# A change to a kernel

A Trainium2 kernel in Tile for eight cores. Each change is traced through the code before it is run; then its result is given, and at the end why.

## The inputs

From the reference program:

~~~python
kernel_name = 'mk_macaron_d1_jaxref_r8_fc5962'
_drawn_inputs = setup_float32
def setup_float32(seed: int=0):
    np.random.seed(seed)
    _w = jnp.asarray
    def _L0_attn_setup():
        import jax, jax.numpy as jnp
        import numpy as np
        B, S, D, H = (2, 256, 128, 16)
        HD = D // H
        MAX_BIAS = 8.0
        def _alibi_bias(T, Sk, dtype):
            slopes = (2.0 ** (-MAX_BIAS / H)) ** jnp.arange(1, H + 1, dtype=dtype)
            qpos = jnp.arange(T)[:, None]
            kpos = jnp.arange(Sk)[None, :]
            rel = -jnp.abs(kpos - qpos).astype(dtype)
            return slopes[:, None, None] * rel[None]
        key = jax.random.key(0)
        ks = jax.random.split(key, 5)
        sc = 1.0 / np.sqrt(D)
        return {'x': jax.random.normal(ks[0], (B, S, D), jnp.float32), 'Wq': jax.random.normal(ks[1], (D, D), jnp.float32) * sc, 'bq': jnp.zeros((D,), jnp.float32), 'Wk': jax.random.normal(ks[2], (D, D), jnp.float32) * sc, 'bk': jnp.zeros((D,), jnp.float32), 'Wv': jax.random.normal(ks[3], (D, D), jnp.float32) * sc, 'bv': jnp.zeros((D,), jnp.float32), 'Wo': jax.random.normal(ks[4], (D, D), jnp.float32) * sc, 'bo': jnp.zeros((D,), jnp.float32)}
    _L0_attn_in = _L0_attn_setup()
    def _L0_ffn_setup():
        import jax, jax.numpy as jnp
        import numpy as np
        B, T, D, E, TOP_K = (4, 512, 128, 8, 2)
        CAPACITY_FACTOR = 1.5
        key = jax.random.key(0)
        k1, k2, k3 = jax.random.split(key, 3)
        x = jax.random.normal(k1, (B, T, D), dtype=jnp.float32)
        Wr = jax.random.normal(k2, (E, D), dtype=jnp.float32) * 0.02
        We = jax.random.normal(k3, (E, D, D), dtype=jnp.float32) * 0.02
        return {'x': x, 'Wr': Wr, 'We': We}
    _L0_ffn_in = _L0_ffn_setup()
    _d = {'L0_attn_x': _L0_attn_in['x'], 'L0_attn_Wq': _L0_attn_in['Wq'], 'L0_attn_bq': _L0_attn_in['bq'], 'L0_attn_Wk': _L0_attn_in['Wk'], 'L0_attn_bk': _L0_attn_in['bk'], 'L0_attn_Wv': _L0_attn_in['Wv'], 'L0_attn_bv': _L0_attn_in['bv'], 'L0_attn_Wo': _L0_attn_in['Wo'], 'L0_attn_bo': _L0_attn_in['bo'], 'L0_ffn_Wr': _L0_ffn_in['Wr'], 'L0_ffn_We': _L0_ffn_in['We']}
    _x0 = _d['L0_attn_x']
    _d['L0_attn_x'] = jax.random.normal(jax.random.fold_in(jax.random.key(0), 1), (16, 512, 128), dtype=_x0.dtype)
    del _x0
    return _d
def setup_float32(seed=0):
    import zlib
    import numpy as np
    out = dict(_drawn_inputs(seed))
    spreads = {'L0_attn_bq': (0.0, 0.333),
     'L0_attn_bk': (0.0, 0.8),
     'L0_attn_bv': (0.0, 0.1),
     'L0_attn_bo': (0.0, 0.1)}
    factors = {}
    for name, (base, spread) in spreads.items():
        noise = np.random.default_rng([zlib.crc32(name.encode()), seed]).standard_normal(out[name].shape)
        drawn = base * np.exp(spread * noise) if base else spread * noise
        out[name] = jnp.asarray(drawn.astype(out[name].dtype))
    for name, factor in factors.items():
        out[name] = (out[name] * factor).astype(out[name].dtype)
    return out
def setup_inputs():
    return {k: jnp.asarray(v).astype(jnp.bfloat16) for k, v in setup_float32(0).items()}
~~~

## The kernel

This version passes the check below. Lines that stand in the diff are not repeated here, as marked.

~~~python
import ml_dtypes
import numpy as np
import concourse.bass as bass
from concourse import mybir
F32 = mybir.dt.float32
BF16 = mybir.dt.bfloat16
ALU = mybir.AluOpType
ACTF = mybir.ActivationFunctionType
P = 128
NT = 4
NB = 2
E = 8
H = 16
HD = 8
CAP = 193.0
EPS = 1e-5
def input_shard_spec():
    return {"L0_attn_x": (("core_a", "core_b", "hbm"), None, None)}
def _consts():
# ... lines 20 to 26 stand in the diff
    w = np.exp(slopes[None, None, :] * (kl - 64 - 128 * dl))
    w[w < 1.2e-38] = 0.0
    winv = np.exp(-slopes[None, :] * (np.arange(P, dtype=np.float64)[:, None] - 64))
    qmask = (np.arange(P)[:, None] % 32 // HD == np.arange(4)[None, :])
    cf = np.concatenate([w.reshape(P, NT * H), winv, qmask], axis=1).astype(np.float32)
    return cb, cf
def bcast(ap, dim, n):
# ... lines 34 to 39 stand in the diff
    out = outs[0]
# ... lines 41 to 285 stand in the diff
~~~

## The check

Each version is built for the chip and then run in the instruction-level simulator with its race detector on. The run must end, and the outputs must be finite and agree with the reference within bounds. A version can fail by a data race, a semaphore race, a deadlock, NaN or inf, wrong values, a read of memory that it has not written, or a refusal by the build. The simulator fills memory that was never written with NaN and refuses most reads of bytes that still belong to an earlier tile. Tile gives a tile its slot at its first write; tiles of one tag take their slots in the order in which the code first writes them, while other ready work may be reordered; a deadlock over slots is found when the kernel is built.

## Change 1, to the kernel above

~~~diff
--- before.py
+++ after.py
@@ -20,7 +20,8 @@
     ident = np.eye(P, dtype=np.float32)
     tri = np.triu(np.ones((P, P), np.float32), 1)
     ones = np.ones((P, P), np.float32)
-    cb = np.concatenate([ident, tri, ones], axis=1).astype(ml_dtypes.bfloat16)
+    cen = ident - 1.0 / P
+    cb = np.concatenate([ident, tri, ones, cen], axis=1).astype(ml_dtypes.bfloat16)
     slopes = (2.0 ** (-8.0 / H)) ** np.arange(1, H + 1, dtype=np.float64)
     kl = np.arange(P, dtype=np.float64)[:, None, None]
     dl = np.arange(NT, dtype=np.float64)[None, :, None]
@@ -34,6 +35,104 @@
     shape = list(ap.shape)
     ap = ap.unsqueeze(dim)
     return ap.to_broadcast(shape[:dim] + [n] + shape[dim:])
+class Plan:
+    LAT = {"PE": 110, "ACT": 140, "DVE": 130, "POOL": 90, "DMA": 0}
+    def __init__(self):
+        self.ops = []
+        self.writer = {}
+        self.readers = {}
+        self.psum = {}
+    def op(self, eng, cost, fn, r=(), w=(), mode=0, boost=0, at=0):
+        o = dict(
+            id=len(self.ops), eng=eng, cost=cost, fn=fn, deps=set(), succ=[], mode=mode,
+            boost=boost, at=at, ps_new=[], ps_use=[],
+        )
+        for k in r:
+            if k in self.writer:
+                o["deps"].add(self.writer[k])
+            self.readers.setdefault(k, set()).add(o["id"])
+        for k in w:
+            if k in self.writer:
+                o["deps"].add(self.writer[k])
+            o["deps"] |= self.readers.pop(k, set())
+            self.writer[k] = o["id"]
+        o["deps"].discard(o["id"])
+        for k in list(r) + list(w):
+            p = k[0] if isinstance(k, tuple) else k
+            if p in self.psum:
+                if not self.psum[p]["users"]:
+                    o["ps_new"].append(p)
+                if o["id"] not in self.psum[p]["users"]:
+                    self.psum[p]["users"].append(o["id"])
+                    o["ps_use"].append(p)
+        self.ops.append(o)
+        return o
+    def bank(self, name, cls):
+        self.psum[name] = dict(cls=cls, users=[], slot=None)
+    def schedule(self, slots):
+        ops = self.ops
+        for o in ops:
+            for d in o["deps"]:
+                ops[d]["succ"].append(o["id"])
+        for o in reversed(ops):
+            o["rank"] = o["cost"] + o["boost"] + max(
+                (self.LAT[o["eng"]] + ops[q]["rank"] for q in o["succ"]), default=0
+            )
+        free = {c: {n: 0 for n in range(k)} for c, k in slots.items()}
+        left = {p: len(v["users"]) for p, v in self.psum.items()}
+        pend = {p: 0 for p in self.psum}
+        ndep = [len(o["deps"]) for o in ops]
+        ready_at = [o["at"] for o in ops]
+        clock = {"PE": 0, "ACT": 0, "DVE": 0, "POOL": 0, "DMA": 0}
+        mode = 0
+        avail = [o["id"] for o in ops if not o["deps"]]
+        order = []
+        while len(order) < len(ops):
+            best = None
+            for n in avail:
+                o = ops[n]
+                t = max(ready_at[n], clock[o["eng"]] if o["eng"] != "DMA" else 0)
+                ok = True
+                for p in o["ps_new"]:
+                    fr = free[self.psum[p]["cls"]]
+                    if not fr:
+                        ok = False
+                        break
+                    t = max(t, min(fr.values()))
+                if not ok:
+                    continue
+                key = (t, -o["rank"], n)
+                if best is None or key < best[0]:
+                    best = (key, n)
+            assert best is not None, "plan is stuck"
+            t0 = best[0][0]
+            n = best[1]
+            o = ops[n]
+            avail.remove(n)
+            for p in o["ps_new"]:
+                fr = free[self.psum[p]["cls"]]
+                slot = min(fr, key=lambda z: (fr[z], z))
+                del fr[slot]
+                self.psum[p]["slot"] = slot
+            cost = o["cost"]
+            if o["eng"] == "PE" and o["mode"] != mode:
+                mode = o["mode"]
+                cost += 108
+            end = t0 + cost
+            clock[o["eng"]] = end
+            o["start"], o["end"] = t0, end
+            for p in o["ps_use"]:
+                left[p] -= 1
+                pend[p] = max(pend[p], end + self.LAT[o["eng"]])
+                if left[p] == 0:
+                    free[self.psum[p]["cls"]][self.psum[p]["slot"]] = pend[p]
+            for q in o["succ"]:
+                ready_at[q] = max(ready_at[q], end + self.LAT[o["eng"]])
+                ndep[q] -= 1
+                if ndep[q] == 0:
+                    avail.append(q)
+            order.append(n)
+        return sorted(order, key=lambda n: (ops[n]["start"], order.index(n)))
 def kernel(tc, ins, outs):
     nc = tc.nc
     x_in = ins["L0_attn_x"]
@@ -41,245 +140,409 @@
     cb_np, cf_np = _consts()
     cb_d = nc.inline_tensor(cb_np, name="cb_d")
     cf_d = nc.inline_tensor(cf_np, name="cf_d")
+    pl = Plan()
+    op = pl.op
     with (
         tc.sbuf_pool(name="const", bufs=1) as cp,
         tc.sbuf_pool(name="keep", bufs=1) as kp,
-        tc.sbuf_pool(name="work", bufs=3) as wk,
-        tc.sbuf_pool(name="pt", bufs=6) as ptp,
-        tc.psum_pool(name="ps_s", bufs=2) as ps_s,
-        tc.psum_pool(name="ps_av", bufs=1) as ps_av,
-        tc.psum_pool(name="ps_m", bufs=3) as ps_m,
+        tc.sbuf_pool(name="pt", bufs=14) as ptp,
+        tc.psum_pool(name="ps", bufs=1) as psp,
     ):
         x_sb = [kp.tile([P, NB, P], BF16, name=f"x{i}") for i in range(NT)]
         xv = x_in[:, :, :].rearrange("b (i p) d -> i p b d", p=P)
-        cb = cp.tile([P, 3 * P], BF16, name="cb")
+        cb = cp.tile([P, 4 * P], BF16, name="cb")
         cf = cp.tile([P, NT * H + H + 4], F32, name="cf")
         wr = cp.tile([P, E], BF16, name="wr")
         we = cp.tile([P, E, P], BF16, name="we")
+        wrc = cp.tile([P, E], BF16, name="wrc")
+        wec = cp.tile([P, E, P], BF16, name="wec")
         wq = cp.tile([P, P], BF16, name="wq")
         wk_ = cp.tile([P, P], BF16, name="wk_")
         wv = cp.tile([P, P], BF16, name="wv")
         wo = cp.tile([P, P], BF16, name="wo")
         bq = cp.tile([P, 1], BF16, name="bq")
         bv = cp.tile([P, 1], BF16, name="bv")
-        bo = cp.tile([P, P], BF16, name="bo")
+        bo = cp.tile([1, P], BF16, name="bo")
         nc.sync.dma_start(x_sb[0][:], xv[0])
         nc.scalar.dma_start(cb[:], cb_d[:, :])
-        nc.gpsimd.dma_start(we[:], ins["L0_ffn_We"][:, :, :].rearrange("e d f -> d e f"))
-        nc.sync.dma_start(wr[:], ins["L0_ffn_Wr"][:, :].rearrange("e d -> d e"))
-        nc.scalar.dma_start(cf[:], cf_d[:, :])
+        nc.sync.dma_start(we[:], ins["L0_ffn_We"][:, :, :].rearrange("e d f -> d e f"))
+        nc.scalar.dma_start(wr[:], ins["L0_ffn_Wr"][:, :].rearrange("e d -> d e"))
         nc.sync.dma_start(x_sb[1][:], xv[1])
         nc.sync.dma_start(wq[:], ins["L0_attn_Wq"][:, :])
-        nc.scalar.dma_start(wk_[:], ins["L0_attn_Wk"][:, :])
+        nc.sync.dma_start(wk_[:], ins["L0_attn_Wk"][:, :])
+        nc.sync.dma_start(bq[:], ins["L0_attn_bq"][:].unsqueeze(1))
+        nc.sync.dma_start(cf[:], cf_d[:, :])
         nc.sync.dma_start(wv[:], ins["L0_attn_Wv"][:, :])
-        nc.sync.dma_start(bq[:], ins["L0_attn_bq"][:].unsqueeze(1))
         nc.sync.dma_start(x_sb[2][:], xv[2])
         nc.sync.dma_start(x_sb[3][:], xv[3])
         nc.sync.dma_start(wo[:], ins["L0_attn_Wo"][:, :])
         nc.sync.dma_start(bv[:], ins["L0_attn_bv"][:].unsqueeze(1))
-        nc.sync.dma_start(bo[:], ins["L0_attn_bo"][:].unsqueeze(0).to_broadcast([P, P]))
+        nc.sync.dma_start(bo[:], ins["L0_attn_bo"][:].unsqueeze(0))
         ident = cb[:, 0:P]
         tri = cb[:, P : 2 * P]
         ones = cb[:, 2 * P : 3 * P]
+        cen = cb[:, 3 * P : 4 * P]
         wtab = cf[:, 0 : NT * H].rearrange("p (t h) -> p t h", h=H)
-        winv = cf[:, NT * H : NT * H + H]
         qmask = cf[:, NT * H + H :]
         mhalf = cp.tile([P, NB], F32, name="mhalf")
-        nc.gpsimd.memset(mhalf[:], -0.5)
         bqf = cp.tile([P, 1], F32, name="bqf")
-        nc.gpsimd.tensor_copy(bqf[:], bq[:])
-        bvb = cp.tile([P, P], BF16, name="bvb")
-        nc.gpsimd.tensor_copy(bvb[:], bv[:].to_broadcast([P, P]))
+        bop = cp.tile([1, P], BF16, name="bop")
+        warm = cp.tile([P, 1], F32, name="warm")
         vp = [
             [kp.tile([P, NT - j, H, 10], BF16, name=f"vp{b}_{j}") for j in range(NT)]
             for b in range(NB)
         ]
+        kt = [kp.tile([P, NB, P], BF16, name=f"kt{i}") for i in range(NT)]
+        qm = [kp.tile([P, 4, NB, P], BF16, name=f"qm{i}") for i in range(NT)]
+        x1 = [kp.tile([P, NB, P], BF16, name=f"x1_{i}") for i in range(NT)]
+        x2 = [kp.tile([P, NB, P], BF16, name=f"x2_{i}") for i in range(NT)]
+        mine = [kp.tile([P, NB, P], BF16, name=f"mine{i}") for i in range(NT)]
+        sends = [(0, 0, 2), (1, 0, 2), (2, 0, 2), (3, 0, 1), (3, 1, 2)]
+        every = [
+            kp.tile([P, 8, (b1 - b0) * P], BF16, name=f"every{n}")
+            for n, (i, b0, b1) in enumerate(sends)
+        ]
+        T = {}
+        def sb(name, shape, dt):
+            T[name] = kp.tile(shape, dt, name=name)
+            return T[name]
+        def ps(name, cls, shape, dt):
+            pl.bank(name, cls)
+            def get():
+                if name not in T:
+                    tag = f"{cls}{pl.psum[name]['slot']}"
+                    T[name] = psp.tile(shape, dt, name=name, tag=tag)
+                return T[name]
+            return get
+        def PE(cost, fn, r, w, **kw):
+            op("PE", cost, fn, r, w, **kw)
+        def ACT(cost, fn, r, w, **kw):
+            op("ACT", cost, fn, r, w, **kw)
+        def DVE(cost, fn, r, w, **kw):
+            op("DVE", cost, fn, r, w, **kw)
+        def POOL(cost, fn, r, w, **kw):
+            op("POOL", cost, fn, r, w, **kw)
+        def loaded(at, *keys):
+            op("DMA", 0, lambda: None, (), keys, at=at)
+        loaded(0, "x0")
+        loaded(400, "cb")
+        loaded(700, "wr")
+        loaded(1700, "we")
+        loaded(2200, "x1s")
+        loaded(2800, "wq", "wk")
+        loaded(3000, "bq")
+        loaded(3300, "cf")
+        loaded(3600, "wv")
+        loaded(4300, "x2s")
+        loaded(4700, "x3s")
+        loaded(5200, "wo", "bv", "bo")
+        xkey = ["x0", "x1s", "x2s", "x3s"]
+        POOL(60, lambda: nc.gpsimd.memset(mhalf[:], -0.5), [], ["mhalf"], boost=9000)
+        g = ps("wrp", "m", [P, E], F32)
+        PE(60, lambda g=g: nc.tensor.matmul(g()[:], cen, wr[:], start=True, stop=True),
+           ["cb", "wr"], ["wrp"])
+        DVE(85, lambda g=g: nc.vector.tensor_copy(wrc[:], g()[:]), ["wrp"], ["wrc"])
+        for hf in range(2):
+            g = ps(f"wep{hf}", "m", [P, 4, P], F32)
+            sl = slice(4 * hf, 4 * hf + 4)
+            PE(250, lambda g=g, sl=sl: nc.tensor.matmul(
+                g()[:], cen, we[:, sl, :], start=True, stop=True), ["cb", "we"], [f"wep{hf}"])
+            ACT(478, lambda g=g, sl=sl: nc.scalar.copy(wec[:, sl, :], g()[:]),
+                [f"wep{hf}"], [f"wec{hf}"])
+        POOL(124, lambda: nc.gpsimd.tensor_copy(bqf[:], bq[:]), ["bq"], ["bqf"])
         for j in range(NT):
             for b in range(NB):
-                nc.gpsimd.memset(vp[b][j][:, :, :, 9:10], 1.0)
-                nc.gpsimd.tensor_copy(
-                    vp[b][j][:, :, :, 8:9], wtab[:, 0 : NT - j, :].unsqueeze(3)
-                )
-        bo_bc = cp.tile([P, P], F32, name="bo_bc")
-        kt = [kp.tile([P, NB, P], BF16, name=f"kt{i}") for i in range(NT)]
-        qm = [[kp.tile([P, 4, P], BF16, name=f"qm{b}_{i}") for i in range(NT)] for b in range(NB)]
-        x1b = [kp.tile([P, NB, P], F32, name=f"x1b{i}") for i in range(NT)]
-        x2 = [kp.tile([P, NB, P], F32, name=f"x2_{i}") for i in range(NT)]
-        mine = kp.tile([P, NT, NB, P], BF16, name="mine")
-        sels = {}
-        def layernorm_T(xin, tagp):
-            st = wk.tile([P, NB, 6], F32, name="st")
-            mv = wk.tile([P, NB, 2], F32, name="mv")
-            for b in range(NB):
-                nc.vector.bn_stats(st[:, b, :], xin[:, b, :])
-            for b in range(NB):
-                nc.vector.bn_aggr(mv[:, b, :], st[:, b, :])
-            rs = wk.tile([P, NB], F32, name="rs")
-            nc.gpsimd.tensor_scalar(rs[:], mv[:, :, 1], EPS, None, ALU.add)
-            nc.gpsimd.tensor_tensor(rs[:], rs[:], mhalf[:], ALU.pow)
-            xn = wk.tile([P, NB, P], BF16, name="xn")
-            for b in range(NB):
-                nc.vector.tensor_scalar(
-                    xn[:, b, :], xin[:, b, :], mv[:, b, 0:1], rs[:, b : b + 1],
-                    ALU.subtract, ALU.mult,
-                )
-            tp = ps_m.tile([P, NB, P], BF16, name="tp", tag="m")
-            for b in range(NB):
-                nc.tensor.transpose(tp[:, b, :], xn[:, b, :], ident)
-            xt = wk.tile([P, NB, P], BF16, name="xt" + tagp)
-            nc.vector.tensor_copy(xt[:], tp[:])
+                n = (NT - j) * 71
+                POOL(n, lambda j=j, b=b: nc.gpsimd.memset(vp[b][j][:, :, :, 9:10], 1.0),
+                     [], [f"vp{b}{j}c"])
+                POOL(n, lambda j=j, b=b: nc.gpsimd.tensor_copy(
+                    vp[b][j][:, :, :, 8:9], wtab[:, 0 : NT - j, :].unsqueeze(3)),
+                    ["cf"], [f"vp{b}{j}c"])
+        g = ps("bops", "m", [1, P], F32)
+        def f_bop(g=g):
+            nc.tensor.matmul(g()[:], bv[:], wo[:], start=True, stop=False)
+            nc.tensor.matmul(g()[:], ident[0:1, 0:1], bo[:], start=False, stop=True)
+        PE(120, f_bop, ["bv", "wo", "bo", "cb"], ["bops"])
+        ACT(160, lambda g=g: nc.scalar.copy(bop[:], g()[:]), ["bops"], ["bop"])
+        def stats(t, x, xk, bs):
+            n = len(bs)
+            st = sb(f"{t}st", [P, n, 6], F32)
+            mv = sb(f"{t}mv", [P, n, 2], F32)
+            ve = sb(f"{t}ve", [P, n], F32)
+            rs = sb(f"{t}rs", [P, n], F32)
+            for a, b in enumerate(bs):
+                DVE(202, lambda a=a, b=b: nc.vector.bn_stats(st[:, a, :], x[:, b, :]),
+                    [xk(b)], [f"{t}st{a}"])
+            for a, b in enumerate(bs):
+                DVE(75, lambda a=a: nc.vector.bn_aggr(mv[:, a, :], st[:, a, :]),
+                    [f"{t}st{a}"], [f"{t}mv{a}"])
+            mvk = [f"{t}mv{a}" for a in range(n)]
+            DVE(70, lambda: nc.vector.tensor_scalar(ve[:], mv[:, :, 1], EPS, None, ALU.add),
+                mvk, [f"{t}ve"])
+            POOL(664, lambda: nc.gpsimd.tensor_tensor(rs[:], ve[:], mhalf[:, 0:n], ALU.pow),
+                 [f"{t}ve", "mhalf"], [f"{t}rs"])
+            return mv, rs
+        def transposed(t, src, srck, bs, eng):
+            n = len(bs)
+            g = ps(f"{t}tp", "m", [P, n, P], BF16)
+            xt = sb(f"{t}xt", [P, n, P], BF16)
+            for a, b in enumerate(bs):
+                PE(70, lambda a=a, b=b: nc.tensor.transpose(g()[:, a, :], src[:, b, :], ident),
+                   [srck(b), "cb"], [(f"{t}tp", a)])
+            tk = [(f"{t}tp", a) for a in range(n)]
+            if eng == "ACT":
+                ACT(51 + 107 * n, lambda: nc.scalar.copy(xt[:], g()[:]), tk, [f"{t}xt"])
+            else:
+                DVE(66 + 67 * n, lambda: nc.vector.tensor_copy(xt[:], g()[:]), tk, [f"{t}xt"])
             return xt
-        def moe(key, i, xin, xout):
-            xt = layernorm_T(xin, "m")
-            lg = ps_m.tile([P, NB, E], F32, name="lg", tag="m")
-            for b in range(NB):
-                nc.tensor.matmul(lg[:, b, :], xt[:, b, :], wr[:], start=True, stop=True)
-            m8 = wk.tile([P, NB, 8], F32, name="m8")
-            for b in range(NB):
-                nc.vector.max(m8[:, b, :], lg[:, b, :])
-            sel = kp.tile([P, NB, E], BF16, name=f"sel{key}{i}")
-            sels[key, i] = sel
-            nc.vector.tensor_tensor(
-                sel[:], lg[:], m8[:, :, 1:2].to_broadcast([P, NB, E]), ALU.is_ge
-            )
-            dl = wk.tile([P, NB, E], F32, name="dl")
-            nc.vector.tensor_tensor(
-                dl[:], lg[:], m8[:, :, 0:1].to_broadcast([P, NB, E]), ALU.subtract
-            )
-            pos = ps_m.tile([P, NB, E], F32, name="pos", tag="m")
-            for j in range(i + 1):
-                nc.tensor.matmul(
-                    pos[:], tri if j == i else ones, sels[key, j][:],
-                    start=(j == 0), stop=(j == i),
-                )
-            ex = wk.tile([P, NB, E], F32, name="ex")
-            nc.scalar.activation(ex[:], dl[:], ACTF.Exp)
-            es = wk.tile([P, NB, E], F32, name="es")
-            nc.vector.tensor_tensor(es[:], ex[:], sel[:], ALU.mult)
-            den = wk.tile([P, NB], F32, name="den")
-            nc.vector.tensor_reduce(den[:], es[:], axis=mybir.AxisListType.X, op=ALU.add)
-            rd = wk.tile([P, NB], F32, name="rd")
-            nc.vector.reciprocal(rd[:], den[:])
-            gk = wk.tile([P, NB, E], F32, name="gk")
-            nc.vector.scalar_tensor_tensor(gk[:], pos[:], CAP, es[:], ALU.is_lt, ALU.mult)
-            g = wk.tile([P, NB, E], F32, name="g")
-            nc.vector.scalar_tensor_tensor(
-                g[:], gk[:], 0.5, rd[:].unsqueeze(2).to_broadcast([P, NB, E]),
-                ALU.mult, ALU.mult,
-            )
-            yg = wk.tile([P, E, NB, P], BF16, name="yg")
-            for b in range(NB):
+        def moe(key, i, bs, x, xk, xo, xok, eng_t, eng_o, act_e):
+            t = f"{key}{i}{bs[0]}"
+            n = len(bs)
+            mv, rs = stats(t, x, xk, bs)
+            xt = transposed(t, x, xk, bs, eng_t)
+            lg = ps(f"{t}lg", "m", [P, n, E], F32)
+            def f_lg():
+                for a in range(n):
+                    nc.tensor.matmul(lg()[:, a, :], xt[:, a, :], wrc[:], start=True, stop=True)
+            PE(60 * n, f_lg, [f"{t}xt", "wrc"], [f"{t}lg"])
+            m8 = sb(f"{t}m8", [P, n, 8], F32)
+            for a in range(n):
+                DVE(73, lambda a=a: nc.vector.max(m8[:, a, :], lg()[:, a, :]),
+                    [f"{t}lg"], [f"{t}m8{a}"])
+            m8k = [f"{t}m8{a}" for a in range(n)]
+            sel = sb(f"{t}sel", [P, n, E], BF16)
+            DVE(85, lambda: nc.vector.tensor_tensor(
+                sel[:], lg()[:], m8[:, :, 1:2].to_broadcast([P, n, E]), ALU.is_ge),
+                m8k + [f"{t}lg"], [f"{t}sel"])
+            mid = sb(f"{t}mid", [P, n], F32)
+            DVE(70, lambda: nc.vector.tensor_tensor(mid[:], m8[:, :, 0], m8[:, :, 1], ALU.add),
+                m8k, [f"{t}mid"])
+            dd = sb(f"{t}dd", [P, n, E], F32)
+            DVE(85, lambda: nc.vector.scalar_tensor_tensor(
+                dd[:], mid[:].unsqueeze(2).to_broadcast([P, n, E]), -0.5, lg()[:],
+                ALU.mult, ALU.add), [f"{t}mid", f"{t}lg"], [f"{t}dd"])
+            rsb = rs[:].unsqueeze(2).to_broadcast([P, n, E])
+            dr = sb(f"{t}dr", [P, n, E], F32)
+            DVE(85, lambda: nc.vector.tensor_tensor(dr[:], dd[:], rsb, ALU.mult),
+                [f"{t}dd", f"{t}rs"], [f"{t}dr"])
+            th = sb(f"{t}th", [P, n, E], F32)
+            ACT(107, lambda: nc.scalar.activation(th[:], dr[:], ACTF.Tanh), [f"{t}dr"], [f"{t}th"])
+            pos = ps(f"{t}pos", "m", [P, n, E], F32)
+            prev = []
+            for j in range(i):
+                both = T[f"{key}{j}0sel"]
+                prev.append((both[:, bs[0] : bs[0] + n, :], f"{key}{j}0sel"))
+            def f_pos():
+                for m, (ap, _) in enumerate(prev):
+                    nc.tensor.matmul(pos()[:], ones, ap, start=(m == 0), stop=False)
+                nc.tensor.matmul(pos()[:], tri, sel[:], start=(not prev), stop=True)
+            PE(50 * (i + 1), f_pos, [f"{t}sel", "cb"] + [k for _, k in prev], [f"{t}pos", f"{t}posd"])
+            gs = sb(f"{t}gs", [P, n, E], F32)
+            DVE(85, lambda: nc.vector.scalar_tensor_tensor(
+                gs[:], pos()[:], CAP, sel[:], ALU.is_lt, ALU.mult),
+                [f"{t}pos", f"{t}sel"], [f"{t}gs"])
+            gr = sb(f"{t}gr", [P, n, E], F32)
+            DVE(85, lambda: nc.vector.scalar_tensor_tensor(
+                gr[:], gs[:], 0.25, rsb, ALU.mult, ALU.mult), [f"{t}gs", f"{t}rs"], [f"{t}gr"])
+            gt = sb(f"{t}g", [P, n, E], F32)
+            DVE(85, lambda: nc.vector.scalar_tensor_tensor(
+                gt[:], th[:], 1.0, gr[:], ALU.add, ALU.mult), [f"{t}th", f"{t}gr"], [f"{t}g"])
+            yg = sb(f"{t}yg", [P, E, n, P], BF16)
+            ygk = []
+            for a in range(n):
                 for hf in range(2):
-                    y = ps_m.tile([P, 4, P], F32, name="y", tag="m")
-                    nc.tensor.matmul(
-                        y[:], xt[:, b, :], we[:, 4 * hf : 4 * hf + 4, :], start=True, stop=True
-                    )
-                    nc.vector.tensor_tensor(
-                        yg[:, 4 * hf : 4 * hf + 4, b, :], y[:],
-                        g[:, b, 4 * hf : 4 * hf + 4].unsqueeze(2).to_broadcast([P, 4, P]),
-                        ALU.mult,
-                    )
-            mo = ps_m.tile([P, NB, P], F32, name="mo", tag="m")
-            for e in range(E):
-                nc.tensor.matmul(
-                    mo[:], ident, yg[:, e, :, :], start=(e == 0), stop=(e == E - 1)
-                )
-            nc.vector.tensor_tensor(xout, xin[:], mo[:], ALU.add)
-        def qkv(i, x1):
-            xt = layernorm_T(x1, "a")
-            nc.gpsimd.tensor_tensor(
-                x1b[i][:], x1[:], bo_bc[:].unsqueeze(1).to_broadcast([P, NB, P]), ALU.add
-            )
-            qk = ps_m.tile([P, 2, NB, P], F32, name="qk", tag="m")
-            nc.tensor.matmul(qk[:, 0], wq[:], xt[:], start=True, stop=True)
-            nc.tensor.matmul(qk[:, 1], wk_[:], xt[:], start=True, stop=True)
-            nc.vector.tensor_copy(kt[i][:], qk[:, 1])
-            for b in range(NB):
-                nc.vector.scalar_tensor_tensor(
-                    qm[b][i][:], qk[:, 0, b, :].unsqueeze(1).to_broadcast([P, 4, P]),
-                    bqf[:], qmask.unsqueeze(2).to_broadcast([P, 4, P]), ALU.add, ALU.mult,
-                )
-            v = ps_m.tile([P, NB, P], F32, name="v", tag="m")
-            for b in range(NB):
-                nc.tensor.matmul(v[:, b, :], xt[:, b, :], wv[:], start=True, stop=True)
-            for b in range(NB):
-                nd = NT - i
-                vb = v[:, b, :].rearrange("p (h d) -> p h d", d=HD)
-                nc.vector.tensor_tensor(
+                    yk = f"{t}y{a}{hf}"
+                    y = ps(yk, "m", [P, 4, P], F32)
+                    PE(230, lambda a=a, hf=hf, y=y: nc.tensor.matmul(
+                        y()[:], xt[:, a, :], wec[:, 4 * hf : 4 * hf + 4, :],
+                        start=True, stop=True), [f"{t}xt", f"wec{hf}", f"{t}posd"], [yk])
+                    na = act_e if hf == 1 else 0
+                    if na < 4:
+                        nd = 4 - na
+                        k = f"{t}yg{a}{hf}d"
+                        ygk.append(k)
+                        DVE(69 + 133 * nd, lambda a=a, hf=hf, y=y, nd=nd: nc.vector.tensor_tensor(
+                            yg[:, 4 * hf : 4 * hf + nd, a, :], y()[:, 0:nd, :],
+                            gt[:, a, 4 * hf : 4 * hf + nd].unsqueeze(2).to_broadcast([P, nd, P]),
+                            ALU.mult), [f"{t}g", yk], [k])
+                    for q in range(4 - na, 4):
+                        k = f"{t}yg{a}{hf}{q}"
+                        ygk.append(k)
+                        e = 4 * hf + q
+                        ACT(251, lambda a=a, e=e, q=q, y=y: nc.scalar.activation(
+                            yg[:, e, a, :], y()[:, q, :], ACTF.Copy, scale=gt[:, a, e : e + 1]),
+                            [f"{t}g", yk], [k])
+            mo = ps(f"{t}mo", "m", [P, n, P], F32)
+            b0 = bs[0]
+            def f_mo():
+                nc.tensor.matmul(mo()[:], ident, x[:, b0 : b0 + n, :], start=True, stop=False)
+                for e in range(E):
+                    nc.tensor.matmul(mo()[:], ident, yg[:, e, :, :], start=False, stop=(e == E - 1))
+            PE((30 + 55 * n) * 9, f_mo, ygk + [xk(b) for b in bs] + ["cb"], [f"{t}mo"])
+            okeys = [xok(b) for b in bs]
+            if eng_o == "ACT":
+                ACT(51 + 107 * n, lambda: nc.scalar.copy(xo[:, b0 : b0 + n, :], mo()[:]),
+                    [f"{t}mo"], okeys)
+            else:
+                DVE(69 + 133 * n, lambda: nc.vector.tensor_copy(xo[:, b0 : b0 + n, :], mo()[:]),
+                    [f"{t}mo"], okeys)
+        def qkv(i, bs, eng_t, eng_k, qeng):
+            t = f"q{i}{bs[0]}"
+            n = len(bs)
+            b0 = bs[0]
+            x = x1[i]
+            xk = lambda b: f"x1_{i}{b}"
+            mv, rs = stats(t, x, xk, bs)
+            xn = sb(f"{t}xn", [P, NB, P], BF16)
+            for a, b in enumerate(bs):
+                DVE(223, lambda a=a, b=b: nc.vector.tensor_scalar(
+                    xn[:, b, :], x[:, b, :], mv[:, a, 0:1], rs[:, a : a + 1],
+                    ALU.subtract, ALU.mult), [xk(b), f"{t}mv{a}", f"{t}rs"], [f"{t}xn{b}"])
+            xt = transposed(t, xn, lambda b: f"{t}xn{b}", bs, eng_t)
+            qp = ps(f"{t}qk", "m", [P, 2, n, P], F32)
+            PE(30 + 55 * n, lambda: nc.tensor.matmul(qp()[:, 0], wq[:], xt[:], start=True, stop=True),
+               [f"{t}xt", "wq"], [(f"{t}qk", 0)])
+            PE(30 + 55 * n, lambda: nc.tensor.matmul(qp()[:, 1], wk_[:], xt[:], start=True, stop=True),
+               [f"{t}xt", "wk"], [(f"{t}qk", 1)])
+            kk = [f"kt{i}{b}" for b in bs]
+            if eng_k == "ACT":
+                ACT(51 + 107 * n, lambda: nc.scalar.copy(kt[i][:, b0 : b0 + n, :], qp()[:, 1]),
+                    [(f"{t}qk", 1)], kk)
+            else:
+                DVE(69 + 133 * n, lambda: nc.vector.tensor_copy(kt[i][:, b0 : b0 + n, :], qp()[:, 1]),
+                    [(f"{t}qk", 1)], kk)
+            if qeng == "DVE":
+                for a, b in enumerate(bs):
+                    DVE(663, lambda a=a, b=b: nc.vector.scalar_tensor_tensor(
+                        qm[i][:, :, b, :], qp()[:, 0, a, :].unsqueeze(1).to_broadcast([P, 4, P]),
+                        bqf[:], qmask.unsqueeze(2).to_broadcast([P, 4, P]), ALU.add, ALU.mult),
+                        [(f"{t}qk", 0), "bqf", "cf"], [f"qm{i}{b}{c}" for c in range(4)])
+            else:
+                qs = sb(f"{t}qs", [P, n, P], BF16)
+                ACT(144 + 107 * n, lambda: nc.scalar.activation(
+                    qs[:], qp()[:, 0], ACTF.Identity, bias=bqf[:]),
+                    [(f"{t}qk", 0), "bqf"], [f"{t}qs"])
+                for c in range(4):
+                    POOL(100 + 130 * n, lambda c=c: nc.gpsimd.tensor_scalar(
+                        qm[i][:, c, b0 : b0 + n, :], qs[:], qmask[:, c : c + 1], None, ALU.mult),
+                        [f"{t}qs", "cf"], [f"qm{i}{b}{c}" for b in bs])
+            vps = ps(f"{t}v", "m", [P, n, P], F32)
+            for a in range(n):
+                PE(70, lambda a=a: nc.tensor.matmul(
+                    vps()[:, a, :], xt[:, a, :], wv[:], start=True, stop=True),
+                    [f"{t}xt", "wv"], [(f"{t}v", a)])
+            nd = NT - i
+            for a, b in enumerate(bs):
+                DVE(69 + 133 * nd, lambda a=a, b=b: nc.vector.tensor_tensor(
                     vp[b][i][:, :, :, 0:8],
-                    vb.unsqueeze(1).to_broadcast([P, nd, H, HD]),
-                    wtab[:, 0:nd, :].unsqueeze(3).to_broadcast([P, nd, H, HD]),
-                    ALU.mult,
-                )
-        def attn(i, b):
-            av = ps_av.tile([P, H, 10], F32, name="av")
-            n = 0
-            for j in range(i + 1):
-                for hf in range(2):
-                    s = ps_s.tile([P, 2, 4, P], F32, name="s")
+                    vps()[:, a, :].rearrange("p (h d) -> p h d", d=HD).unsqueeze(1)
+                    .to_broadcast([P, nd, H, HD]),
+                    wtab[:, 0:nd, :].unsqueeze(3).to_broadcast([P, nd, H, HD]), ALU.mult),
+                    [(f"{t}v", a), "cf"], [f"vp{b}{i}"])
+        def attn(i, b, eng_e):
+            t = f"t{i}{b}"
+            av = ps(f"{t}av", "av", [P, H, 10], F32)
+            steps = [(j, hf) for j in range(i + 1) for hf in range(2)]
+            for m, (j, hf) in enumerate(steps):
+                sk = f"{t}s{j}{hf}"
+                s = ps(sk, "s", [P, 2, 4, P], F32)
+                def f_s(j=j, hf=hf, s=s):
                     for g2 in range(2):
                         r = 32 * (2 * hf + g2)
                         nc.tensor.matmul(
-                            s[:, g2], kt[j][r : r + 32, b, :], qm[b][i][r : r + 32, :, :],
+                            s()[:, g2], kt[j][r : r + 32, b, :], qm[i][r : r + 32, :, b, :],
                             start=True, stop=True,
                         )
+                PE(440, f_s, [f"kt{j}{b}"] + [f"qm{i}{b}{c}" for c in range(4)], [sk], mode=1)
+                pk = f"{t}p{j}{hf}"
+                def f_e(s=s, pk=pk):
                     pt = ptp.tile([P, 8, P], BF16, name="pt")
+                    T[pk] = pt
                     nc.scalar.activation(
-                        pt[:], s[:].rearrange("p a c q -> p (a c) q"), ACTF.Exp,
+                        pt[:], s()[:].rearrange("p a c q -> p (a c) q"), ACTF.Exp,
                         scale=float(HD) ** -0.5,
                     )
-                    if j == i:
-                        nc.gpsimd.affine_select(
-                            out=pt[:], in_=pt[:], pattern=[[0, 8], [1, P]],
-                            compare_op=ALU.is_ge, fill=0.0, base=0, channel_multiplier=-1,
-                        )
+                ACT(904, f_e, [sk], [pk])
+                if j == i:
+                    POOL(1100, lambda pk=pk: nc.gpsimd.affine_select(
+                        out=T[pk][:], in_=T[pk][:], pattern=[[0, 8], [1, P]],
+                        compare_op=ALU.is_ge, fill=0.0, base=0, channel_multiplier=-1),
+                        [pk], [pk])
+                def f_av(m=m, j=j, hf=hf, pk=pk):
                     for hh in range(8):
                         h = 8 * hf + hh
                         nc.tensor.matmul(
-                            av[:, h, :], pt[:, hh, :], vp[b][j][:, i - j, h, :],
-                            start=(n == 0), stop=(n == 16 * (i + 1) - 1),
+                            av()[:, h, :], T[pk][:, hh, :], vp[b][j][:, i - j, h, :],
+                            start=(m == 0 and hh == 0), stop=(m == len(steps) - 1 and hh == 7),
                             skip_group_check=True,
                         )
-                        n += 1
-            rc = wk.tile([P, H], F32, name="rc")
-            nc.vector.reciprocal(rc[:], av[:, :, 8])
-            o = wk.tile([P, H, HD], BF16, name="o")
-            nc.vector.tensor_tensor(
-                o[:], av[:, :, 0:8], rc[:].unsqueeze(2).to_broadcast([P, H, HD]), ALU.mult
-            )
-            ot_ps = ps_m.tile([P, P], BF16, name="ot_ps", tag="m")
-            nc.tensor.transpose(ot_ps[:], o[:].rearrange("p h d -> p (h d)"), ident)
-            ot = wk.tile([P, P], BF16, name="ot")
-            nc.vector.tensor_copy(ot[:], ot_ps[:])
-            wo_ps = ps_m.tile([P, P], F32, name="wo_ps", tag="m")
-            nc.tensor.matmul(wo_ps[:], ot[:], wo[:], start=True, stop=True)
-            nc.vector.tensor_tensor(x2[i][:, b, :], x1b[i][:, b, :], wo_ps[:], ALU.add)
-        x1 = [kp.tile([P, NB, P], F32, name=f"x1_{i}") for i in range(NT)]
-        moe("a", 0, x_sb[0], x1[0][:])
-        bop = ps_m.tile([P, P], F32, name="bop", tag="m")
-        nc.tensor.matmul(bop[:], bvb[:], wo[:], start=True, stop=True)
-        nc.vector.tensor_tensor(bo_bc[:], bop[:], bo[:], ALU.add)
-        qkv(0, x1[0])
-        for i in range(NT):
-            for b in range(NB):
-                attn(i, b)
-            if i + 1 < NT:
-                moe("a", i + 1, x_sb[i + 1], x1[i + 1][:])
-                qkv(i + 1, x1[i + 1])
-            moe("b", i, x2[i], mine[:, i])
-        every = kp.tile([P, 8, NT * NB * P], BF16, name="every")
+                PE(240, f_av, [pk, f"vp{b}{j}", f"vp{b}{j}c"], [f"{t}av"])
+            rc = sb(f"{t}rc", [P, H], F32)
+            DVE(165, lambda: nc.vector.reciprocal(rc[:], av()[:, :, 8]), [f"{t}av"], [f"{t}rc"])
+            o = sb(f"{t}o", [P, H, HD], BF16)
+            DVE(202, lambda: nc.vector.tensor_tensor(
+                o[:], av()[:, :, 0:8], rc[:].unsqueeze(2).to_broadcast([P, H, HD]), ALU.mult),
+                [f"{t}av", f"{t}rc"], [f"{t}o"])
+            otp = ps(f"{t}otp", "m", [P, P], BF16)
+            PE(70, lambda: nc.tensor.transpose(otp()[:], o[:].rearrange("p h d -> p (h d)"), ident),
+               [f"{t}o", "cb"], [f"{t}otp"])
+            ot = sb(f"{t}ot", [P, P], BF16)
+            if eng_e == "ACT":
+                ACT(160, lambda: nc.scalar.copy(ot[:], otp()[:]), [f"{t}otp"], [f"{t}ot"])
+            else:
+                DVE(133, lambda: nc.vector.tensor_copy(ot[:], otp()[:]), [f"{t}otp"], [f"{t}ot"])
+            wop = ps(f"{t}wo", "m", [P, P], F32)
+            def f_wo():
+                nc.tensor.matmul(wop()[:], ident, x1[i][:, b, :], start=True, stop=False)
+                nc.tensor.matmul(wop()[:], ones[0:1, :], bop[:], start=False, stop=False)
+                nc.tensor.matmul(wop()[:], ot[:], wo[:], start=False, stop=True)
+            PE(200, f_wo, [f"{t}ot", "wo", "bop", "cb", f"x1_{i}{b}"], [f"{t}wo"])
+            if eng_e == "ACT":
+                ACT(160, lambda: nc.scalar.copy(x2[i][:, b, :], wop()[:]), [f"{t}wo"], [f"x2_{i}{b}"])
+            else:
+                DVE(202, lambda: nc.vector.tensor_copy(x2[i][:, b, :], wop()[:]),
+                    [f"{t}wo"], [f"x2_{i}{b}"])
+        groups = [list(range(8))]
+        ov = out[:, :, :].rearrange("(r b) (i p) d -> i b p r d", b=NB, p=P)
         with tc.collective(
-            replica_groups=[list(range(8))], shared_outs=[every[:]], sems=1
+            replica_groups=groups, shared_outs=[e[:] for e in every], sems=len(sends)
         ) as cc:
-            (recv,) = cc.sems
-            cc.remote_dma_broadcast_einops(
-                every[:], mine[:].rearrange("p i b d -> p (i b d)"),
-                remote_sem=recv, repeat="R p f -> S p R f",
-            )
-            cc.wait_inc(recv, 16, acquire=[every[:]])
-        ov = out[:, :, :].rearrange("(r b) (i p) d -> r p i b d", b=NB, p=P)
-        engs = [nc.sync, nc.scalar]
-        for r in range(8):
-            ev = every[:, r, :].rearrange("p (i b d) -> p i b d", b=NB, d=P)
-            for b in range(NB):
-                engs[(r + b) % 2].dma_start(out=ov[r, :, :, b], in_=ev[:, :, b])
+            def send(n):
+                i, b0, b1 = sends[n]
+                def f_send():
+                    cc.remote_dma_broadcast_einops(
+                        every[n][:], mine[i][:, b0:b1, :].rearrange("p b d -> p (b d)"),
+                        remote_sem=cc.sems[n], repeat="R p f -> S p R f",
+                    )
+                    cc.wait_inc(cc.sems[n], 16, acquire=[every[n][:]])
+                    for b in range(b0, b1):
+                        nc.sync.dma_start(
+                            out=ov[i, b], in_=every[n][:, :, (b - b0) * P : (b - b0 + 1) * P]
+                        )
+                POOL(100, f_send, [f"mine{i}{b}" for b in range(b0, b1)], [f"send{n}"])
+            for i in range(NT):
+                early = i == 0
+                moe("a", i, [0, 1], x_sb[i], lambda b, i=i: xkey[i], x1[i],
+                    lambda b, i=i: f"x1_{i}{b}", "ACT" if i < 2 else "DVE",
+                    "ACT", 3 if i < 2 else 1)
+                qkv(i, [0, 1], "ACT" if i < 2 else "DVE", "ACT", "DVE" if early else "POOL")
+            for i in range(NT):
+                for b in range(NB):
+                    attn(i, b, "ACT" if i == 3 and b == 1 else "DVE")
+                x2k = lambda b, i=i: f"x2_{i}{b}"
+                mk = lambda b, i=i: f"mine{i}{b}"
+                if i < NT - 1:
+                    moe("b", i, [0, 1], x2[i], x2k, mine[i], mk, "DVE", "DVE", 1)
+                    send(i)
+                else:
+                    moe("b", i, [0], x2[i], x2k, mine[i], mk, "DVE", "DVE", 1)
+                    send(NT - 1)
+                    moe("b", i, [1], x2[i], x2k, mine[i], mk, "ACT", "ACT", 3)
+                    send(NT)
+            order = pl.schedule({"s": 2, "m": 3, "av": 1})
+            ET = mybir.EngineType
+            with tc.manual_schedule(
+                engines={ET.PE, ET.Activation, ET.DVE, ET.Pool}
+            ):
+                for n in order:
+                    pl.ops[n]["fn"]()
~~~

### Trace

1. Hunks in order.
   - `_consts`: `cb` grows to 4 blocks; `cen = ident - 1/P` is added.
   - `Plan`: a build-time list scheduler with PSUM classes `s`, `m`, `av`.
   - Pools: `pt` goes from 6 to 14 buffers. One PSUM pool has `bufs=1` and tags `s0,s1,m0..m2,av0`.
   - Tiles: new `wrc`, `wec`, `bop`, `x1`, `x2` in BF16, `qm` as `[P,4,NB,P]`, four `mine`, five `every`; `warm` is unused.
   - MoE: raw `x` meets centred weights, and tanh replaces softmax.
   - qkv, attention: some copies move to ACT, and query masks move to POOL for i>0.
   - Output: five sends, five semaphores, and stores per `ov[i, b]`, all under `tc.manual_schedule`.

2. Constants and loads. 127/128 and -1/128 are exact in BF16. `cb` is `[P, 4*P]`, matching its DMA. `bo` is `[1,P]`, loaded from `unsqueeze(0)`. `wr`, `we`, `wq`, `wk_`, `wv`, `wo`, `bv`, `bq` and `cf` each keep a load. `warm` has no reader. Closed.

3. PSUM space. An `s` tile `[P,2,4,P]` F32 is 4096 B, two banks; two tags make four. The largest `m` tiles, `[P,4,P]` and `[P,2,2,P]` F32, are 2048 B; three tags make three banks. `av` is 16*10*4 = 640 B, one bank. The total is exactly 8. The two `g2` matmuls with row offsets r and r+32 land in different banks of `s`, so the row-tile collision does not arise.

4. Does a reused PSUM tag get its new first write emitted before the old tile's last reader? `schedule` frees a slot only when `left[p] == 0`, at `end + LAT`, and the op with the new bank in `ps_new` starts no earlier than `min(fr.values())`. The emission is sorted by `start`, so every old user precedes the op that carries the new tile's bank in `ps_new`. Checking that each bank's users are listed: `lg` is read by max, `sel` and `dd`, each with `{t}lg`; `pos` by `gs`; each `y` by DVE and ACT readers with `yk`; `qk` and `v` by tuple keys whose first member is the bank name; `av` by `rc` and `o`. None is missing.

5. Can the plan hold all three `m` slots for ever? `y` is allocated only after `posd`, so `lg` and `pos` were already issued, and `gt` then needs only SBUF values. `wo` waits on `bop` before it takes a bank. The two-batch transpose of MoE b can take a slot when `x2_i0` is ready and hold it until `x2_i1`. Three such holds (i=0,1,2) would block, but attn(0,1) becomes ready with attn(0,0), long before i=2's keys exist through two more MoE and qkv rounds. Filling all three needs attn(0,1) starved throughout. Unlikely, and the `assert` would show it at build.

6. MoE algebra. `matmul(wrp, cen, wr)` gives cen.T @ wr, and cen is symmetric, so x @ wrc equals (x - mean) @ wr. Since rs > 0, the top two are unchanged. `dd` is lg - (m0+m1)/2, so the first expert has (m0-m1)/2; tanh of that times rs, plus 1, times 0.5 is the two-way softmax. The factor `0.25` is 0.5 for this and the old 0.5, and `rs` scales the unnormalised `y`. `f_mo` adds `x` through `ident`. The values match up to BF16 rounding.

7. Slices and first writes. `prev` for b at i=3 uses `T["b00sel"]`, `b10sel`, `b20sel`, all `[P,2,E]`, sliced `bs[0]:bs[0]+n`. For batch [1], that is 1:2, matching `pos` `[P,1,E]`. For `act_e`=3, DVE writes expert 4 and ACT experts 5,6,7; for 1, DVE writes 4,5,6 and ACT 7. All eight experts are written before `f_mo`, which lists `ygk`.

8. Operand legality. POOL touches `rs`, `ve`, `mhalf`, `qs`, `qmask`, `qm`, `pt`, `vp`, `bq`, `bqf`, `wtab`, `mine` and `every`, all SBUF; the Trainium skill's PSUM page bars GpSimd from PSUM, and none is used. Each DVE instruction has at most one PSUM tensor: `lg` beside `m8` or `mid`, `pos` beside `sel`, `y` beside `gt`. All start at partition 0, so no quadrant mismatch arises. Every PSUM write is by PE, and the BF16 ones are transposes.

9. Bias rows. `f_bop` has lhsT `bv` `[P,1]`, giving `[1,P]`, then adds `bo` through a 1x1 identity. `f_wo` starts with `x1`, adds ones by `bop`, then `ot @ wo`: one group, one start, one stop. The attention weights sum to one after division by column 8, so bv folds correctly.

10. Query layout. DVE writes `qm[i][:, :, b, :]` as `[P,4,P]`; POOL writes each `c` for both batches. `f_s` reads `qm[i][r:r+32, :, b, :]`, 4x128 = 512 columns, and depends on all four `c` keys. `av` has start only at m=0, hh=0; the remaining heads meet clear bits and overwrite first, as the skill's PSUM page describes for one clear per bank.

11. The `pt` ring is outside the plan: could exp number n+14 precede the release of pt n in a cycle? There are 2*2*(1+2+3+4) = 40 exps. A pt waits on `f_av`, and the only `av` slot belongs to one (i,b). If attn(3,0) holds `av` while attn(3,1) runs beside it, up to 8 tiles of (3,1) wait, plus about two or three of (3,0) in flight and the diagonal ones behind `affine_select`: roughly 11 to 12. Exceeding 14 could come from a third attention starved of ACT while it holds `av`. Remaining rank depends mostly on the distance to the chain's end, so an attention holding `av` could lose some ties to i=3's early steps. The exact maximum needs the full plan. ACT at 904 per exp is slower than PE at 680 per step, which keeps the backlog small. Not excluded; it is the main risk, and it would be a build deadlock.

12. Sends. Each `every[n]` is `[P,8,256]` or `[P,8,128]`, matching the source `(b d)` width. Each semaphore has one broadcast and one wait for 16, the old count. All cores run the same order, and send n precedes wait n, so a POOL wait cannot hold back a peer's matching send. The store reads `every[n]` after `acquire`; `ov[i, b]` is `[P,8,128]` with r as core. All (i,b) pairs are covered by `sends`, (3,0) and (3,1) separately. No semaphore is shared.

13. SBUF growth. `yg` is 32 KiB, `pt` 28 KiB, `every` 16 KiB, `qm` 8 KiB, `vp` about 6 KiB; with the rest, far under 208 KiB.

14. Weighing. No fault is certain. The riskiest access is the `pt` write beyond 14 outstanding tiles, limited by ACT's pace and the in-order `av` consumption. The riskiest PSUM reuse closes at `free[...] = pend[p]`. The forecast is a pass, with a slot deadlock as the leading alternative.

Verdict before the run: it passes the check (chance of passing: 71 in 100).

### Result

The version deadlocked.

~~~text
concourse.bass_interp.DeadlockException: Deadlock detected!
Tile pt_831 (needed by I-832, InstActivation from kernel.py::461) is waiting for a slot of tag 'pt' (without tag= or offset=, a tile's tag is its name) of pool 'pt' (bufs=14); all of that tag's slots are held by pt_719, pt_724, pt_736, pt_750, pt_755, pt_760, pt_765, pt_771, pt_777, pt_783, pt_794, pt_808, pt_821, pt_826.
Tile t11s11_839 (needed by I-840, InstMatmult from kernel.py::452) is waiting for a slot of tag 's1' of pool 'ps' (bufs=1); all of that tag's slots are held by t01s01_828.
If the tiles on a line above must be live at the same time, raise bufs= for their tag or give some of them another tag.
Core 0, ins I-838, InstActivation from kernel.py::461 deadlocked waiting for instruction I-832, InstActivation from kernel.py::461 to start in instruction I-838
Core 0, ins I-841, InstMatmult from kernel.py::452 deadlocked waiting for instruction I-840, InstMatmult from kernel.py::452 to start in instruction I-841
Core 0, ins I-842, InstTensorScalarAffineSelect from kernel.py::467 deadlocked waiting for instruction I-832, InstActivation from kernel.py::461 to complete in instruction I-842
Core 0, ins I-844, InstActivation from kernel.py::461 deadlocked waiting for instruction I-840, InstMatmult from kernel.py::452 to complete in instruction I-844
Core 0, ins I-844, InstActivation from kernel.py::461 deadlocked waiting for instruction I-841, InstMatmult from kernel.py::452 to complete in instruction I-844
Core 0, ins I-844, InstActivation from kernel.py::461 deadlocked waiting for instruction I-838, InstActivation from kernel.py::461 to start in instruction I-844
Core 0, ins I-846, InstMatmult from kernel.py::452 deadlocked waiting for instruction I-841, InstMatmult from kernel.py::452 to start in instruction I-846
Core 0, ins I-848, InstTensorScalarAffineSelect from kernel.py::467 deadlocked waiting for instruction I-838, InstActivation from kernel.py::461 to complete in instruction I-848
[cut]
~~~

## Trying a fix

Step 11 found this: `pt_831`, needed by I-832, waits for tag `pt` (bufs=14), all 14 slots held; exps run ahead of the only `av` slot. `t11s11_839` waits behind `t01s01_828`. `Plan` never counts `pt`, so a repair needs a slot for each of the 40 exps.

~~~diff
--- before.py
+++ after.py
@@ -146,5 +146,5 @@
         tc.sbuf_pool(name="const", bufs=1) as cp,
         tc.sbuf_pool(name="keep", bufs=1) as kp,
-        tc.sbuf_pool(name="pt", bufs=14) as ptp,
+        tc.sbuf_pool(name="pt", bufs=40) as ptp,
         tc.psum_pool(name="ps", bufs=1) as psp,
     ):
~~~

With 40 buffers for 40 exps no `pt` write waits for a slot, so of the slots only the planned PSUM ones still order the engines, and the data runs forward in the emitted order. The ring grows from 28 to 80 KiB per partition; the other tiles come to roughly 105 KiB, so the total stays under 208 KiB. What remains is a hidden fault: wrong values from the BF16 residuals and centred router weights, or a race around the five sends. A pass is more likely. Chance of passing: 73 in 100.

The patched version passed the check.

The pass confirms that the full `pt` ring caused the deadlock, and that no second fault the check sees lay behind it; the patched version was not run on a chip. The patch cures the fault and keeps the planned order; it gives up 52 KiB of SBUF per partition. "a repair needs a slot for each of the 40 exps" is too strong: that number suffices, and counting `pt` in `Plan.schedule` would be another place to mend.

## Why change 1 failed

A rotating slot comes back only after its tile's last reader. Where `tc.manual_schedule` fixes each engine's order, a reader which must free a slot must not stand behind the write that waits for it. `schedule` models the slots of the PSUM classes it is given, but `ptp` is outside them. Before the change, `attn(i, b)` wrote each step's scores, exp and `av` matmuls together, with no manual order, so six buffers were enough.

On a chip. The build stops while the instructions are being ordered, so no program exists and nothing reaches a chip.

The trace in hindsight. Step 11 reached the right place and then estimated: "roughly 11 to 12", with "ACT at 904 per exp is slower than PE" offered as what keeps the backlog small. That pace compares engine costs alone; a `pt` is freed by `f_av`, which also waits for the single `av` bank, the `vp` values and, on the diagonal, `affine_select`. The count covered only attn(3,0) and attn(3,1), while the message names score tiles of `t01` and `t11`. Replaying the printed costs would have given the emitted order, in which it can be checked whether an `f_av` that must free a slot stands behind a waiting exp. Step 14 should not have turned the estimate into a limit.

Step 5 weighed holds of `m` slots by likelihood; the planner decides that by its assertion, and the build got past it. Step 12 speaks of a POOL wait, but `cc.wait_inc` holds no engine by default; later accesses of `every[n]` wait. Step 13 holds: even 40 `pt` tiles of 2 KiB fitted in the patched version.

To carry over. When a change fixes engine order from its own plan, list every rotating tag that the plan does not model. Either bound its live tiles by `bufs`, or show in the emitted order that no reader which must free a slot stands, directly or through other engines, behind the write that waits for it; a bound that only rests on engine pace leaves the deadlock open.
